# A change to a kernel

A Trainium2 kernel in Tile. Each change is traced through the code before it is run; then its result is given, and at the end why.

## The inputs

The reference program's inputs, by name, type and shape:

~~~text
x: float32 [16, 192, 56, 56]
L0_conv_Wk: float32 [192, 192]
L0_conv_Wv: float32 [192, 192]
L0_conv_Wr: float32 [192, 192]
L0_conv_Wo: float32 [192, 192]
L0_conv_ln_g: float32 [192]
L0_conv_ln_b: float32 [192]
L0_conv_w_decay: float32 [192]
L0_conv_u: float32 [192]
L1_conv_Wk: float32 [192, 192]
L1_conv_Wv: float32 [192, 192]
L1_conv_Wr: float32 [192, 192]
L1_conv_Wo: float32 [192, 192]
L1_conv_ln_g: float32 [192]
L1_conv_ln_b: float32 [192]
L1_conv_w_decay: float32 [192]
L1_conv_u: float32 [192]
L2_conv_Wk: float32 [192, 192]
L2_conv_Wv: float32 [192, 192]
L2_conv_Wr: float32 [192, 192]
L2_conv_Wo: float32 [192, 192]
L2_conv_ln_g: float32 [192]
L2_conv_ln_b: float32 [192]
L2_conv_w_decay: float32 [192]
L2_conv_u: float32 [192]
L3_conv_conv_w: float32 [192, 384]
L3_conv_conv_b: float32 [192]
L3_conv_bn_gamma: float32 [192]
L3_conv_bn_beta: float32 [192]
L3_conv_bn_mean: float32 [192]
L3_conv_bn_var: float32 [192]
~~~

## The kernel

This version passes the check below. Parts that the changes do not touch are left out, as marked.

~~~python
from contextlib import ExitStack
import numpy as np
import concourse.bass as bass
import concourse.tile as tile
from concourse import mybir
from concourse._compat import with_exitstack
F32 = mybir.dt.float32
I32 = mybir.dt.int32
AF = mybir.ActivationFunctionType
ALU = mybir.AluOpType
P = 128
C = 192
H = 56
W = 56
T = H * W
CH = 224
NCH = T // CH
WCOLS = 448
SHIFT = 2 * W
NEG_INF = -1e38
EPS = 1e-5
NLAYERS = 3
TABLES = "natural_log_exp_and_others"
L = 448
NL = T // L
FCOLS = 640
GCOLS = 576
# ... lines 28 to 37 left out
def general_path(ctx: ExitStack, tc: tile.TileContext, x, wproj, wconv, wconst, ones, vecs, out):
    nc = tc.nc
    V, S, G, PE = nc.vector, nc.scalar, nc.gpsimd, nc.tensor
    npairs = x.shape[0] // 2
    const = ctx.enter_context(tc.tile_pool(name="const", bufs=1))
    big = ctx.enter_context(tc.tile_pool(name="big", bufs=3))
    work = ctx.enter_context(tc.tile_pool(name="work", bufs=20))
    half = ctx.enter_context(tc.tile_pool(name="half", bufs=4))
    small = ctx.enter_context(tc.tile_pool(name="small", bufs=2))
    psum = ctx.enter_context(tc.tile_pool(name="psum", bufs=3, space=bass.MemoryType.PSUM))
    psvar = ctx.enter_context(tc.tile_pool(name="psvar", bufs=1, space=bass.MemoryType.PSUM))
    AC = slice(0, 3, 2)
    ngen = [0]
    def name(s):
        ngen[0] += 1
        return f"{s}_{ngen[0]}"
# ... lines 54 to 56 left out
        return psum.tile([P, 3, 256], F32, tag="ps", name=name(s))
# ... lines 58 to 67 left out
        xt = big.tile([P, 3, T], F32, tag="big", name=name("x"))
# ... lines 69 to 76 left out
    gmat = const.tile([P, WCOLS], F32, tag="gmat", name="gmat")
    cmat = const.tile([P, WCOLS], F32, tag="cmat", name="cmat")
# ... lines 79 to 96 left out
    def project(ps, terms, n):
        last = len(terms) - 1
        for j in (0, 2):
            rows = slice(0, 64) if j == 0 else slice(64, P)
            for i, (w, r) in enumerate(terms):
                PE.matmul(ps[:, j, :n], w[:, 0:P], r(slice(0, P), j), start=(i == 0), stop=False)
                PE.matmul(ps[:, j, :n], w[rows, C : C + P], r(rows, 1), start=False, stop=(i == last))
            if j == 0:
                for i, (w, r) in enumerate(terms):
                    PE.matmul(ps[:, 1, :n], w[:, C + P : WCOLS], r(slice(0, P), 1), start=(i == 0), stop=False)
                    PE.matmul(ps[0:64, 1, :n], w[:, P:C], r(slice(0, P), 0), start=False, stop=(i == last))
                    PE.matmul(ps[64:P, 1, :n], w[:, P:C], r(slice(0, P), 2), start=False, stop=(i == last))
    def of(t):
        return lambda rows, j: t[rows, j, :]
# ... lines 111 to 119 left out
        wo = wsb[l][3]
        bt = small.tile([P, 3, 1], F32, tag="s3", name=name("lnb"))
# ... lines 122 to 124 left out
        ps = pstile("pswob")
        project(ps, [(wo, of(bt))], 1)
        wob = const.tile([P, 2], F32, tag=f"wob{l}", name=f"wob{l}")
# ... lines 128 to 143 left out
    params = [layer_params(l) for l in range(NLAYERS)]
    conv_inv, conv_bias = conv_params()
    def new_stats():
        return small.tile([P, 3, NCH, 6], F32, tag="stats", name=name("stats"))
# ... lines 148 to 150 left out
    def group_norm(stats):
        mv = small.tile([P, 3, 2], F32, tag="mv", name=name("mv"))
        for j in range(3):
            V.bn_aggr(mv[:, j, :], stats[:, j, :, :].rearrange("p c s -> p (c s)"))
        ps = pstile("psgm")
        project(ps, [(gmat, lambda rows, j: mv[rows, j, 0:1])], 1)
        nm = small.tile([P, 3, 1], F32, tag="nm", name=name("nm"))
        V.tensor_scalar(nm, ps[:, :, 0:1], -1.0, None, ALU.mult)
        t = small.tile([P, 3, 1], F32, tag="gt", name=name("gt"))
        V.tensor_add(t, mv[:, :, 0:1], nm)
        V.tensor_mul(t, t, t)
        V.tensor_add(t, t, mv[:, :, 1:2])
        ps = pstile("psgv")
        project(ps, [(gmat, of(t))], 1)
        rstd = small.tile([P, 3, 1], F32, tag="rstd", name=name("rstd"))
        tc.keep_in_program_order(S.activation(rstd, ps[:, :, 0:1], AF.Sqrt, bias=eps))
        V.reciprocal(rstd, rstd)
        return nm, rstd
# ... lines 169 to 174 left out
        todo = []
# ... lines 176 to 179 left out
        for step in range(len(todo) + max(lag for _, lag in stages)):
# ... lines 181 to 184 left out
        w, nw, u, _ = prm
# ... lines 186 to 191 left out
        def scan(s, key, init, data0, data1, op0, op1):
            t = wtile(key, CH + 1)
            if s.prev is None:
                G.memset(t[:, :, first : first + 1], init)
                start = t[:, :, first : first + 1]
            else:
                start = getattr(s.prev, key)[:, :, last : last + 1]
                G.tensor_copy(t[:, :, first : first + 1], start)
            for j in range(3):
                V.tensor_tensor_scan(
                    t[:, j, after][:, order], data0(j), data1[:, j, :][:, order], start[:, j, :], op0, op1
                )
            setattr(s, key, t)
# ... lines 205 to 222 left out
            v_ps = pstile("vps")
# ... lines 224 to 227 left out
            s.den = wtile("den")
# ... lines 229 to 247 left out
        _, _, _, wob = prm = params[l]
        wk, wv, wr, wo = wsb[l]
        nm, rstd = group_norm(stats)
# ... lines 251 to 253 left out
        new = new_stats()
# ... lines 255 to 257 left out
            kps = pstile("kps")
            project(kps, [(wk, of(s.xn))], CH)
            S.activation(k[:, :, s.cols], kps[:, :, :CH], AF.Copy)
        weights, sums, inverse, minus_y = wkv_stages(prm, k, wv, True)
# ... lines 262 to 270 left out
            rps = pstile("rps")
            project(rps, [(wr, of(s.xn))], CH)
            s.sg = wtile("sg")
# ... lines 274 to 281 left out
        weights, sums, inverse, minus_y = wkv_stages(prm, k, wv, False)
# ... lines 283 to 292 left out
            sq = wtile("sq")
            G.tensor_mul(sq, s.hc, s.hc)
            vp = psvar.tile([P, 2, 512], F32, tag="var", name=name("var"))
# ... lines 296 to 309 left out
            ops = pstile("ops")
# ... lines 311 to 326 left out
    def graph_conv(pr, xt, xn, nm, rstd):
        for c in range(NCH):
            normalize(xn[:, :, c * CH : (c + 1) * CH], xt, c, nm, rstd)
        for c in range(NCH):
            lo = c * CH
            cols = slice(lo, lo + CH)
            m, ml = wtile("m"), wtile("ml")
# ... lines 334 to 345 left out
            ps = pstile("cv")
            project(ps, [(wcx, lambda rows, j: xn[rows, j, cols]), (wcj, of(m))], CH)
            g = wtile("g")
            def gelu(js, i):
                S.activation(
                    g[:, js, :], ps[:, js, :CH], AF.Gelu,
                    bias=conv_bias[:, i : i + 1], scale=conv_inv[:, i : i + 1],
# ... lines 353 to 358 left out
    for pr in range(npairs):
        xt = x_cur
        stats = new_stats()
        for c in range(NCH):
            chunk_stats(stats, xt, c)
        for l in range(NLAYERS):
            stats = wkv_layer(l, xt, stats)
        nm, rstd = group_norm(stats)
        xn = big.tile([P, 3, T], F32, tag="big", name=name("xn"))
        if pr + 1 < npairs:
            x_cur = load_x(pr + 1)
        graph_conv(pr, xt, xn, nm, rstd)
@with_exitstack
def fast_path(ctx: ExitStack, tc: tile.TileContext, flag, x, wproj, wfold, wcfold, wconst, wgroup, sums, picks, vecs, out):
    nc = tc.nc
    V, S, G, PE = nc.vector, nc.scalar, nc.gpsimd, nc.tensor
    npairs = x.shape[0] // 2
    const = ctx.enter_context(tc.tile_pool(name="fconst", bufs=1))
# ... lines 377 to 387 stand in the diff
        ngen[0] += 1
        return f"{s}_{ngen[0]}"
    free = [f"slot{i}" for i in range(NSLOTS)]
    class Slot:
        def __init__(self, what):
            self.tag = free.pop(0)
            self.full = keep.tile([P, 3, L + 2], F32, tag=self.tag, name=name(what))
            self.t = self.full[:, :, 0:L]
        def give(self):
            free.append(self.tag)
    def bank(s):
        return psum.tile([P, 512], F32, tag="ps", name=name(s))
    def stile(s, n=1):
        return small.tile([P, 3, n], F32, tag=s, name=name(s))
    def by_channel(fn):
        fn(AC, 0)
        fn(slice(1, 2), 1)
    def column(j):
        return slice(j % 2, j % 2 + 1)
    def load_chunk(run, c):
        s = Slot("x")
        if run.l == 0:
            b0, b1 = 2 * run.pr, 2 * run.pr + 1
            cols = slice(c * L, (c + 1) * L)
            nc.sync.dma_start(s.t[:, 0, :], x[b0, 0:P, cols])
            nc.sync.dma_start(s.t[LO, 1, :], x[b0, P:C, cols])
            nc.sync.dma_start(s.t[HI, 1, :], x[b1, P:C, cols])
            nc.sync.dma_start(s.t[:, 2, :], x[b1, 0:P, cols])
        else:
            nc.sync.dma_start(s.t, run.src[c])
        return s
    vec = const.tile([P, NVEC, 2], F32, tag="vec", name="fvec")
    nc.scalar.dma_start(vec, vecs)
    gmat = const.tile([P, GCOLS], F32, tag="gmat", name="fgmat")
    nc.scalar.dma_start(gmat, wgroup)
    ones = const.tile([P, 3, 32], F32, tag="sums", name="fsums")
    nc.scalar.dma_start(ones, sums)
    pick = const.tile([P, 3, P], F32, tag="picks", name="fpicks")
# ... lines 426 to 435 left out
    def packed(w):
        return lambda j, k: {
            (0, 0): w[:, 0:P], (2, 0): w[:, 0:P],
            (0, 1): w[LO, C : C + P], (2, 1): w[HI, C : C + P],
            (1, 1): w[:, C + P : WCOLS], (1, 0): w[:, P:C], (1, 2): w[:, P:C],
        }[j, k]
    def folded(w):
        return lambda j, k: {
            (0, 0): w[:, 0:P], (2, 0): w[:, C : C + P],
            (0, 1): w[LO, 2 * C : 2 * C + P], (2, 1): w[HI, 2 * C : 2 * C + P],
            (1, 1): w[:, 2 * C + P : FCOLS], (1, 0): w[:, P:C], (1, 2): w[:, C + P : 2 * C],
        }[j, k]
    def full_rows(w):
        return lambda j, k: {
            (0, 0): w[:, 0:P], (2, 0): w[:, 0:P],
# ... lines 451 to 475 stand in the diff
        return lambda rows, j: t[rows, j, :]
    NCHK = 3 * NL + 12
    ok = const.tile([P, NCHK], F32, tag="ok", name="fok")
    G.memset(ok, 1.0)
    limit = const.tile([P, NCHK], F32, tag="limit", name="flimit")
    G.memset(limit[:, 0 : 3 * NL + 3], SUM_MAX)
    G.memset(limit[:, 3 * NL + 3 : 3 * NL + 9], -EDGE_MIN)
    G.memset(limit[:, 3 * NL + 9 : NCHK], 0.0)
    def require(cols, value, bound, op):
        t = small.tile([P, cols.stop - cols.start], F32, tag=f"t{cols.stop - cols.start}", name=name("req"))
# ... lines 486 to 492 left out
    def layer_params(l):
# ... lines 494 to 500 left out
        S.activation(dec, w, AF.Exp, scale=-1.0)
        for j in range(3):
            S.activation(edge[:, j, :], w[:, column(j)], AF.Exp, scale=-float(T))
            S.activation(grow[:, j, :], w[:, column(j)], AF.Exp, scale=float(T))
        G.tensor_scalar(edge, edge, -1.0, None, ALU.mult)
        uw = small.tile([P, 2], F32, tag="p2", name=name("uw"))
        V.tensor_sub(uw, vec[:, b + U_, :], w)
        require(slice(0, 2), uw, UW_MIN, ALU.is_ge)
        require(slice(0, 2), uw, UW_MAX, ALU.is_le)
        S.activation(cc, uw, AF.Exp)
        V.tensor_scalar(cc, cc, -1.0, None, ALU.add)
        wo = wos[l]
        bt = stile("lnb")
# ... lines 514 to 520 stand in the diff
        V.tensor_scalar(wo[:, 0:C], wo[:, 0:C], vec[:, b + GAMMA_, 0:1], None, ALU.mult)
        V.tensor_scalar(wo[:, C:WCOLS], wo[:, C:WCOLS], vec[:, b + GAMMA_, 1:2], None, ALU.mult)
        rest = small.tile([P, C], F32, tag="rest", name=name("rest"))
        V.tensor_copy(rest[:, 0:P], wo[:, C : C + P])
# ... lines 525 to 531 stand in the diff
        V.tensor_copy(wo[HI, C + P + 64 : WCOLS], ps[1][HI, P:C])
        return dec, cc, edge, grow, wob, packed(wo)
    def conv_params():
        inv = const.tile([P, 2], F32, tag="inv", name="finv")
        cb = const.tile([P, 2], F32, tag="cb", name="fcb")
        tmp = const.tile([P, 2], F32, tag="cbt", name="fcbt")
        S.activation(inv, vec[:, BNV, :], AF.Sqrt, bias=eps)
# ... lines 539 to 544 left out
    conv_inv, conv_bias = conv_params()
    cslot = Slot("cmat")
    cmat = cslot.t[:, 0, :]
    nc.scalar.dma_start(cmat, wconst[1])
# ... lines 549 to 596 stand in the diff
            run.weights = kv, None
        else:
            nc.sync.dma_start(kv, wfold[run.l, :, 0:2, :])
# ... lines 600 to 634 stand in the diff
            )
        return s
    def save(run, key, s, col):
        run.carry[key] = stile("c" + key)
        if key == "q":
            S.activation(run.carry[key], s.t[:, :, col : col + 1], AF.Copy)
        else:
            G.tensor_copy(run.carry[key], s.t[:, :, col : col + 1])
    def bonus(run, dst, e, state):
# ... lines 644 to 688 stand in the diff
        den.give()
        if c in (0, NL - 1):
            edge, grow = params[run.l][2:4]
            chk = run.chk[:, 3 * NL : 3 * NL + 9].rearrange("p (k j o) -> p k j o", k=3, o=1)
            col = 0 if c == 0 else L - 1
# ... lines 694 to 762 stand in the diff
        chunk_stats(run.new, xs.t, c, h.t)
# ... lines 764 to 818 stand in the diff
        nc.sync.dma_start(out[b0, 0:P, cols], g.t[:, 0, :])
        nc.sync.dma_start(out[b0, P:C, cols], g.t[LO, 1, :])
        nc.sync.dma_start(out[b1, P:C, cols], g.t[HI, 1, :])
        nc.sync.dma_start(out[b1, 0:P, cols], g.t[:, 2, :])
# ... lines 823 to 932 stand in the diff
    PE.matmul(ps[0:32, 0:1], ones[:, 0, :], least, start=True, stop=True)
    V.tensor_scalar(flag, ps[0:1, 0:1], (P - 0.5) / C, None, ALU.is_lt)
def kernel_body(tc: tile.TileContext, x, wproj, wconv, wconst, ones, vecs, wfold, wcfold, wgroup, sums, picks, out):
    with tc.tile_pool(name="flag", bufs=1) as pool:
# ... lines 937 to 939 left out
        with tc.If(again > 0):
            general_path(tc, x, wproj, wconv, wconst, ones, vecs, out)
# ... lines 942 to 960 left out
def _lay_out(inputs):
# ... lines 962 to 978 left out
    ones = np.full((P, P), 1.0 / C, np.float32)
# ... lines 980 to 985 left out
def kernel(**inputs):
# ... lines 987 to 991 left out
    for key, a in _lay_out(inputs).items():
        a = np.ascontiguousarray(a)
        arrays[f"in_{key}_dram"] = a
        args.append(nc.dram_tensor(f"in_{key}_dram", a.shape, mybir.dt.from_np(a.dtype), kind="ExternalInput").ap())
    args.append(nc.dram_tensor("out_0_dram", (shape[0], C, T), F32, kind="ExternalOutput").ap())
# ... lines 997 to 1000 left out
~~~

## The check

Each version is built for the chip and then run in the instruction-level simulator with its race detector on. The run must end, and the outputs must be finite and agree with the reference within bounds. A version can fail by a data race, a semaphore race, a deadlock, NaN or inf, wrong values, a read of memory that it has not written, or a refusal by the build. The simulator fills memory that was never written with NaN and refuses most reads of bytes that still belong to an earlier tile. Tile gives a tile its slot at its first write; tiles of one tag take their slots in the order in which the code first writes them, while other ready work may be reordered; a deadlock over slots is found when the kernel is built. The race detector takes semaphore waits and drains, with what follows from them, as order. Queue order serves between TensorE's matmuls and transposes, except in the row-tile case below; on another engine it does not order a compute instruction's write after an earlier compute instruction's read, whatever the distance. It also counts as data races, when nothing orders them, two engines on one PSUM bank and 32-partition quadrant, reads included; two matmuls from different row tiles of one tiling mode into one bank and quadrant; and two Pool instructions in which different Q7 cores both read or both write the same 16 partitions, the cores being counted from each operand's start partition. A wait on an engine's compute instruction covers its earlier compute instructions. Most reads of SBUF or PSUM bytes last written under another tensor's name are refused, padding included.

## Change 1, to the kernel above

~~~diff
--- before.py
+++ after.py
@@ -377,11 +377,12 @@
     wpool = ctx.enter_context(tc.tile_pool(name="fweights", bufs=2))
     keep = ctx.enter_context(tc.tile_pool(name="fkeep", bufs=1))
     row = ctx.enter_context(tc.tile_pool(name="frow", bufs=2))
-    small = ctx.enter_context(tc.tile_pool(name="fsmall", bufs=3))
+    small = ctx.enter_context(tc.tile_pool(name="fsmall", bufs=4))
     dram = ctx.enter_context(tc.tile_pool(name="fdram", bufs=1, space=bass.MemoryType.DRAM))
     psum = ctx.enter_context(tc.tile_pool(name="fpsum", bufs=7, space=bass.MemoryType.PSUM))
     psconst = ctx.enter_context(tc.tile_pool(name="fpsconst", bufs=1, space=bass.MemoryType.PSUM))
     AC = slice(0, 3, 2)
+    ORDER = (0, 2, 1)
     LO, HI = slice(0, 64), slice(64, P)
     ngen = [0]
     def name(s):
@@ -451,25 +452,21 @@
             (0, 1): w[:, C : C + P], (2, 1): w[:, C + P : C + 2 * P],
             (1, 1): w[:, C + 2 * P : GCOLS], (1, 0): w[:, P:C], (1, 2): w[:, P:C],
         }[j, k]
-    def project(ps, terms, n):
-        last = len(terms) - 1
-        for i, (w, r) in enumerate(terms):
-            PE.matmul(ps[0][:, :n], w(0, 0), r(slice(0, P), 0), start=(i == 0), stop=False)
-            PE.matmul(ps[2][:, :n], w(2, 0), r(slice(0, P), 2), start=(i == 0), stop=False)
-            PE.matmul(ps[0][:, :n], w(0, 1), r(LO, 1), start=False, stop=(i == last))
-            PE.matmul(ps[2][:, :n], w(2, 1), r(HI, 1), start=False, stop=(i == last))
-        project_rest(ps[1], terms, n)
-    def project_rest(ps, terms, n):
-        last = len(terms) - 1
-        for i, (w, r) in enumerate(terms):
-            PE.matmul(ps[:, :n], w(1, 1), r(slice(0, P), 1), start=(i == 0), stop=False)
-            PE.matmul(ps[LO, :n], w(1, 0), r(slice(0, P), 0), start=False, stop=(i == last))
-            PE.matmul(ps[HI, :n], w(1, 2), r(slice(0, P), 2), start=False, stop=(i == last))
+    def project(ps, w, r, n, start=True, stop=True):
+        PE.matmul(ps[0][:, :n], w(0, 0), r(slice(0, P), 0), start=start, stop=False)
+        PE.matmul(ps[2][:, :n], w(2, 0), r(slice(0, P), 2), start=start, stop=False)
+        PE.matmul(ps[0][:, :n], w(0, 1), r(LO, 1), start=False, stop=stop)
+        PE.matmul(ps[2][:, :n], w(2, 1), r(HI, 1), start=False, stop=stop)
+        project_rest(ps[1], w, r, n, start, stop)
+    def project_rest(ps, w, r, n, start=True, stop=True):
+        PE.matmul(ps[:, :n], w(1, 1), r(slice(0, P), 1), start=start, stop=False)
+        PE.matmul(ps[LO, :n], w(1, 0), r(slice(0, P), 0), start=False, stop=stop)
+        PE.matmul(ps[HI, :n], w(1, 2), r(slice(0, P), 2), start=False, stop=stop)
     def project_small(ps, w, r, n):
         for j in (0, 2):
             PE.matmul(ps[:, j * n : j * n + n], w(j, 0), r(slice(0, P), j), start=True, stop=False)
             PE.matmul(ps[:, j * n : j * n + n], w(j, 1), r(slice(0, P), 1), start=False, stop=True)
-        project_rest(ps[:, n : 2 * n], [(w, r)], n)
+        project_rest(ps[:, n : 2 * n], w, r, n)
     def banks(s):
         return [bank(s) for _ in range(3)]
     def of(t):
@@ -514,7 +511,7 @@
         for j in range(3):
             V.tensor_copy(bt[:, j, :], vec[:, b + BETA_, column(j)])
         ps = banks("pswob")
-        project(ps, [(packed(wo), of(bt))], 1)
+        project(ps, packed(wo), of(bt), 1)
         wob = const.tile([P, 2], F32, tag=f"wob{l}", name=f"fwob{l}")
         V.tensor_copy(wob[:, 0:1], ps[0][:, 0:1])
         V.tensor_copy(wob[:, 1:2], ps[1][:, 0:1])
@@ -525,7 +522,7 @@
         V.tensor_copy(rest[LO, P:C], wo[LO, C + P : C + P + 64])
         V.tensor_copy(rest[HI, P:C], wo[HI, C + P + 64 : WCOLS])
         ps = banks("psctr")
-        project(ps, [(packed(cmat), lambda rows, j: rest[rows, :] if j == 1 else wo[rows, 0:C])], C)
+        project(ps, packed(cmat), lambda rows, j: rest[rows, :] if j == 1 else wo[rows, 0:C], C)
         V.tensor_copy(wo[:, 0:C], ps[0][:, 0:C])
         V.tensor_copy(wo[:, C : C + P], ps[1][:, 0:P])
         V.tensor_copy(wo[LO, C + P : C + P + 64], ps[1][LO, P:C])
@@ -549,48 +546,63 @@
     params = [layer_params(l) for l in range(NLAYERS)]
     cslot.give()
     class Run:
-        def __init__(self, pr, l, stats, src, first):
+        def __init__(self, pr, l, stats, src=None, first=None):
             self.pr, self.l, self.stats, self.src = pr, l, stats, src
-            self.xa, self.xb = {}, {}
+            self.xa, self.xb, self.xz = {}, {}, {}
             if first is not None:
                 self.xa[0] = first
             self.begun = False
+            self.bias, self.carry, self.ps = {}, {}, {}
+            self.ek, self.ekv, self.h, self.den, self.sg, self.rs = {}, {}, {}, {}, {}, {}
+            self.m, self.ml = {}, {}
     def new_stats():
         return small.tile([P, 2, 3, NL], F32, tag="stats", name=name("stats"))
     def chunk_stats(stats, xt, c, junk):
-        for j in range(3):
+        for j in ORDER:
             S.activation(junk[:, j, :], xt[:, j, :], AF.Identity, accum_out=stats[:, 0, j, c : c + 1])
             S.activation(junk[:, j, :], xt[:, j, :], AF.Square, accum_out=stats[:, 1, j, c : c + 1])
-    def group_norm(run):
+    def norm_sums(run):
         mv = small.tile([P, 2, 3], F32, tag="mv", name=name("mv"))
         V.tensor_reduce(mv, run.stats, mybir.AxisListType.X, ALU.add)
-        ps = bank("psg")
-        project_small(ps, full_rows(gmat), lambda rows, j: mv[rows, :, j], 2)
-        m = ps[:, 0:6].rearrange("p (j s) -> p j s", s=2)
-        nm = stile("nm")
+        run.ps["g"] = bank("psg")
+        project_small(run.ps["g"], full_rows(gmat), lambda rows, j: mv[rows, :, j], 2)
+    def norm_var(run):
+        m = run.ps["g"][:, 0:6].rearrange("p (j s) -> p j s", s=2)
+        nm = run.nm = stile("nm")
         V.tensor_scalar(nm, m[:, :, 0:1], -1.0 / T, None, ALU.mult)
-        t = stile("gt")
         m2 = stile("m2")
         V.tensor_mul(m2, nm, nm)
-        var = stile("var")
+        var = run.var = stile("var")
         V.scalar_tensor_tensor(var, m[:, :, 1:2], 1.0 / T, m2, ALU.mult, ALU.subtract)
         V.tensor_scalar(var, var, EPS, None, ALU.add)
-        rstd = stile("rstd")
+        rstd = run.rstd = stile("rstd")
         S.activation(rstd, var, AF.Ln)
         S.activation(rstd, rstd, AF.Exp, scale=-0.5)
         run.chk = small.tile([P, NCHK], F32, tag="chk", name=name("chk"))
         mean_check = run.chk[:, 3 * NL + 9 : NCHK].rearrange("p (j o) -> p j o", o=1)
         V.scalar_tensor_tensor(mean_check, var, -MEAN_MAX, m2, ALU.mult, ALU.add)
-        V.tensor_mul(t, rstd, rstd)
-        V.tensor_mul(t, t, var)
-        V.tensor_scalar(t, t, -0.5, 1.5, ALU.mult, ALU.add)
-        V.tensor_mul(rstd, rstd, t)
-        return nm, rstd
     def fold(eng, w, rstd):
         eng.tensor_scalar(w[:, :, 0:C], w[:, :, 0:C], rstd[:, 0, :], None, ALU.mult)
         eng.tensor_scalar(w[:, :, C : 2 * C], w[:, :, C : 2 * C], rstd[:, 2, :], None, ALU.mult)
         eng.tensor_scalar(w[:, :, 2 * C : FCOLS], w[:, :, 2 * C : FCOLS], rstd[:, 1, :], None, ALU.mult)
-    def load_weights(run):
+    def norm_fold(run):
+        rstd, t = run.rstd, stile("gt")
+        V.tensor_mul(t, rstd, rstd)
+        V.tensor_mul(t, t, run.var)
+        V.tensor_scalar(t, t, -0.5, 1.5, ALU.mult, ALU.add)
+        V.tensor_mul(rstd, rstd, t)
+        w, wr = run.weights
+        if run.l == NLAYERS:
+            V.tensor_sub(w[:, 0, :], w[:, 0, :], w[:, 1, :])
+        fold(V, w, rstd)
+        run.w = [folded(w[:, 0, :]), folded(w[:, 1, :])]
+        if run.l < NLAYERS:
+            fold(G, wr, rstd)
+            run.w.append(folded(wr[:, 0, :]))
+            run.new = new_stats()
+        run.begun = True
+    norms = []
+    def begin_later(run):
         kv = wpool.tile([P, 2, FCOLS], F32, tag="kv", name=name("wkv"))
         if run.l == NLAYERS:
             nc.sync.dma_start(kv, wcfold)
@@ -600,35 +612,42 @@
             r = wpool.tile([P, 1, FCOLS], F32, tag="r", name=name("wr"))
             nc.sync.dma_start(r, wfold[run.l, :, 2:3, :])
             run.weights = kv, r
-    def begin(run):
-        run.begun = True
-        run.nm, rstd = group_norm(run)
-        w, wr = run.weights
-        if run.l == NLAYERS:
-            V.tensor_sub(w[:, 0, :], w[:, 0, :], w[:, 1, :])
-        fold(V, w, rstd)
-        run.w = [folded(w[:, 0, :]), folded(w[:, 1, :])]
-        if run.l == NLAYERS:
-            run.bias = stile("cvb")
+        norms.extend((part, run) for part in (norm_sums, norm_var, norm_fold))
+    def gap():
+        if norms:
+            part, run = norms.pop(0)
+            part(run)
+    def begin_now(run):
+        while not run.begun:
+            gap()
+    def load_ahead(unit):
+        if unit is None:
             return
-        fold(G, wr, rstd)
-        run.w.append(folded(wr[:, 0, :]))
-        run.bias, run.carry = {}, {}
-        run.new = new_stats()
-        run.ek, run.ekv, run.h, run.den, run.sg, run.rs = {}, {}, {}, {}, {}, {}
-    def product(run, what, w, xs, first, sign=1.0):
-        ps = banks(what)
+        kind, run, c = unit
+        chunks = {"A": run.xa, "C": run.xa, "B": run.xb, "Z": run.xz}[kind]
+        if c not in chunks and (kind, c) != ("B", NL - 1):
+            chunks[c] = load_chunk(run, c)
+        if kind == "C" and c not in run.xb:
+            ring = run.xb[c] = Slot("ring")
+            nc.sync.dma_start(ring.t[:, :, 0:SHIFT], run.src[(c - 1) % NL][:, :, L - SHIFT : L])
+            nc.sync.dma_start(ring.t[:, :, SHIFT : 2 * SHIFT], run.src[(c + 1) % NL][:, :, 0:SHIFT])
+    def product(run, what, w, xs, first, eng, sign=1.0):
+        ps = run.ps[what] = banks(what)
         n = L + 1 if first else L
-        project(ps, [(w, lambda rows, j: xs.full[rows, j, 0:n])], n)
+        if first:
+            G.tensor_copy(xs.full[:, :, L : L + 1], run.nm)
+        project(ps, w, lambda rows, j: xs.full[rows, j, 0:n], n)
         if first:
             b = run.bias[what] = stile(what)
-            for j in range(3):
-                V.tensor_scalar(b[:, j, :], ps[j][:, L : L + 1], sign, None, ALU.mult)
-        return ps, run.bias[what]
+            for j in ORDER:
+                if eng is S:
+                    S.activation(b[:, j, :], ps[j][:, L : L + 1], AF.Identity, scale=sign)
+                else:
+                    V.tensor_copy(b[:, j, :], ps[j][:, L : L + 1])
     def scan(run, key, data, order, first, last):
         dec = params[run.l][0]
         s = Slot(key)
-        for j in range(3):
+        for j in ORDER:
             init = 0.0 if first else run.carry[key][:, j, :]
             V.tensor_tensor_scan(
                 s.t[:, j, order], dec[:, column(j)].to_broadcast([P, L]), data.t[:, j, order], init, ALU.mult, ALU.add
@@ -644,45 +663,40 @@
         cc = params[run.l][1]
         by_channel(lambda js, i: V.scalar_tensor_tensor(
             dst.t[:, js, :], e.t[:, js, :], cc[:, i : i + 1], state.t[:, js, :], ALU.mult, ALU.add))
-    def invert(s):
-        S.activation(s.t, s.t, AF.Ln)
-        S.activation(s.t, s.t, AF.Exp, scale=-1.0)
     AHEAD, BACK = slice(0, L, 1), slice(None, None, -1)
-    def a_load(run, c):
-        if c not in run.xa:
-            run.xa[c] = load_chunk(run, c)
     def a_keys(run, c):
-        xs = run.xa[c]
-        if c == 0:
-            G.tensor_copy(xs.full[:, :, L : L + 1], run.nm)
-        ps, b = product(run, "kps", run.w[0], xs, c == 0)
-        e = run.ek[c] = Slot("ek")
-        for j in range(3):
-            S.activation(e.t[:, j, :], ps[j][:, 0:L], AF.Exp, bias=b[:, j, :])
-    def a_q(run, c):
-        q = scan(run, "q", run.ek[c], AHEAD, c == 0, c == NL - 1)
-        save(run, "q", q, L - 1)
-        den = run.den[c] = Slot("den")
-        bonus(run, den, run.ek[c], q)
-        q.give()
-        invert(den)
+        product(run, "k", run.w[0], run.xa[c], c == 0, S)
+        ps, e = run.ps["k"], Slot("ek")
+        run.ek[c] = e
+        for j in ORDER:
+            S.activation(e.t[:, j, :], ps[j][:, 0:L], AF.Exp, bias=run.bias["k"][:, j, :])
     def a_values(run, c):
         xs = run.xa.pop(c)
-        ps, b = product(run, "vps", run.w[1], xs, c == 0)
+        product(run, "v", run.w[1], xs, c == 0, V)
         if c == NL - 1:
             run.xb[c] = xs
         else:
             xs.give()
-        e = run.ekv[c] = Slot("ekv")
-        for j in range(3):
+    def a_ekv(run, c):
+        e, ps, b = Slot("ekv"), run.ps["v"], run.bias["v"]
+        run.ekv[c] = e
+        for j in ORDER:
             V.scalar_tensor_tensor(e.t[:, j, :], ps[j][:, 0:L], b[:, j, :], run.ek[c].t[:, j, :], ALU.add, ALU.mult)
+    def a_q(run, c):
+        run.den[c] = scan(run, "q", run.ek[c], AHEAD, c == 0, c == NL - 1)
+        save(run, "q", run.den[c], L - 1)
     def a_p(run, c):
-        p = scan(run, "p", run.ekv[c], AHEAD, c == 0, c == NL - 1)
+        run.h[c] = scan(run, "p", run.ekv[c], AHEAD, c == 0, c == NL - 1)
         if c < NL - 1:
-            save(run, "p", p, L - 1)
-        run.h[c] = Slot("h")
-        bonus(run, run.h[c], run.ekv[c], p)
-        p.give()
+            save(run, "p", run.h[c], L - 1)
+    def a_den(run, c):
+        bonus(run, run.den[c], run.ek[c], run.den[c])
+    def a_num(run, c):
+        bonus(run, run.h[c], run.ekv[c], run.h[c])
+    def ln(s):
+        S.activation(s.t, s.t, AF.Ln)
+    def exp_minus(s):
+        S.activation(s.t, s.t, AF.Exp, scale=-1.0)
     def a_y(run, c):
         den = run.den.pop(c)
         G.tensor_mul(run.h[c].t, run.h[c].t, den.t)
@@ -694,69 +708,80 @@
             G.tensor_mul(chk[:, 1 if c == 0 else 2], run.ek[c].t[:, :, col : col + 1], edge)
             if c == NL - 1:
                 G.tensor_mul(chk[:, 0], run.carry["q"], grow)
-    def b_load(run, c):
-        if c not in run.xb:
-            run.xb[c] = load_chunk(run, c)
-    def b_q(run, c):
-        q = scan(run, "q", run.ek[c], BACK, c == NL - 1, c == 0)
-        if c > 0:
-            save(run, "q", q, 0)
-        bonus(run, run.ek[c], run.ek[c], q)
-        q.give()
-        invert(run.ek[c])
     def b_gate(run, c):
-        xs = run.xb[c]
-        if c == NL - 1:
-            G.tensor_copy(xs.full[:, :, L : L + 1], run.nm)
-        ps, b = product(run, "rps", run.w[2], xs, c == NL - 1, -1.0)
+        product(run, "r", run.w[2], run.xb[c], c == NL - 1, S, -1.0)
+        ps, b = run.ps["r"], run.bias["r"]
         sg = run.sg[c] = Slot("sg")
-        for j in range(3):
+        for j in ORDER:
             at = j * NL + c
             S.activation(
                 sg.t[:, j, :], ps[j][:, 0:L], AF.Exp, bias=b[:, j, :], scale=-1.0, accum_out=run.chk[:, at : at + 1]
             )
+    def b_sigmoid(run, c):
+        sg = run.sg[c]
         S.activation(sg.t, sg.t, AF.Ln, bias=1.0)
-        S.activation(sg.t, sg.t, AF.Exp, scale=-1.0)
+        exp_minus(sg)
+    def b_q(run, c):
+        run.q = scan(run, "q", run.ek[c], BACK, c == NL - 1, c == 0)
+        if c > 0:
+            save(run, "q", run.q, 0)
+    def b_den(run, c):
+        bonus(run, run.ek[c], run.ek[c], run.q)
+        run.q.give()
+        ln(run.ek[c])
+        exp_minus(run.ek[c])
     def b_p(run, c):
-        p = scan(run, "p", run.ekv[c], BACK, c == NL - 1, c == 0)
+        run.p = scan(run, "p", run.ekv[c], BACK, c == NL - 1, c == 0)
         if c > 0:
-            save(run, "p", p, 0)
-        bonus(run, run.ekv[c], run.ekv[c], p)
-        p.give()
+            save(run, "p", run.p, 0)
+    def b_num(run, c):
+        bonus(run, run.ekv[c], run.ekv[c], run.p)
+        run.p.give()
     def b_mix(run, c):
-        y, h, sg = run.ekv.pop(c), run.h[c], run.sg.pop(c)
-        G.tensor_mul(y.t, y.t, run.ek[c].t)
-        G.tensor_add(h.t, h.t, y.t)
-        G.tensor_mul(h.t, h.t, sg.t)
+        y, h, sg, den = run.ekv.pop(c), run.h[c], run.sg.pop(c), run.ek[c]
+        for j in ORDER:
+            G.tensor_mul(y.t[:, j, :], y.t[:, j, :], den.t[:, j, :])
+            G.tensor_add(h.t[:, j, :], h.t[:, j, :], y.t[:, j, :])
+            G.tensor_mul(h.t[:, j, :], h.t[:, j, :], sg.t[:, j, :])
         y.give()
         sg.give()
-    def b_norm(run, c):
+    def b_squares(run, c):
+        h, sq = run.h[c].t, run.ek[c].t
+        for j in ORDER:
+            S.activation(sq[:, j, :], h[:, j, :], AF.Square)
+    def b_sums(run, c):
         h, sq = run.h[c].t, run.ek.pop(c)
-        S.activation(sq.t, h, AF.Square)
-        st = bank("st")
-        parts = ((h, 0, 1), (h, 2, 2), (sq.t, 0, 1), (sq.t, 2, 2))
-        for i, (t, a, _) in enumerate(parts):
-            PE.matmul(st[32 * i : 32 * i + 32, :L], ones[:, 0, :], t[:, a, :], start=True, stop=False)
-        for i, (t, _, b) in enumerate(parts):
-            PE.matmul(st[32 * i : 32 * i + 32, :L], ones[:, b, :], t[:, 1, :], start=False, stop=True)
+        st = run.ps["st"] = bank("st")
+        for a, t in ((0, h), (2, sq.t)):
+            for i in (0, 1):
+                PE.matmul(st[32 * (a + i) : 32 * (a + i) + 32, :L], ones[:, 0, :], t[:, 2 * i, :], start=True, stop=False)
+            for i in (0, 1):
+                PE.matmul(st[32 * (a + i) : 32 * (a + i) + 32, :L], ones[:, 1 + i, :], t[:, 1, :], start=False, stop=True)
         sq.give()
-        rs = run.rs[c] = row.tile([P, L], F32, tag="rs", name=name("rs"))
+    def b_rs1(run, c):
+        rs, st = row.tile([P, L], F32, tag="rs", name=name("rs")), run.ps["st"]
+        run.rs[c] = rs
         S.activation(rs[HI, :], st[LO, :L], AF.Square)
+    def b_rs2(run, c):
+        rs, st = run.rs[c], run.ps["st"]
         V.tensor_sub(rs[HI, :], st[HI, :L], rs[HI, :])
         S.activation(rs[HI, :], rs[HI, :], AF.Ln, bias=eps4[HI, :])
         S.activation(rs[HI, :], rs[HI, :], AF.Exp, scale=-0.5)
+    def b_spread(run, c):
+        rs = run.rs.pop(c)
+        ps = run.ps["rsb"] = banks("rsb")
+        for j, rows in ((0, slice(64, 96)), (2, slice(96, P)), (1, HI)):
+            PE.matmul(ps[j][:, :L], pick[rows, j, :], rs[rows, :], start=True, stop=True)
     def b_scale(run, c):
-        h, rs = run.h[c].t, run.rs.pop(c)
-        for j in range(3):
-            ps = bank("rsb")
-            PE.matmul(ps[:, :L], pick[HI, j, :], rs[HI, :], start=True, stop=True)
-            V.tensor_mul(h[:, j, :], h[:, j, :], ps[:, :L])
+        h, ps = run.h[c].t, run.ps["rsb"]
+        for j in ORDER:
+            V.tensor_mul(h[:, j, :], h[:, j, :], ps[j][:, :L])
     def b_out(run, c):
-        wob, wo = params[run.l][4:6]
-        h, xs = run.h.pop(c), run.xb.pop(c)
-        ps = banks("ops")
-        project(ps, [(wo, of(h.t))], L)
-        for j in range(3):
+        run.ps["o"] = banks("ops")
+        project(run.ps["o"], params[run.l][5], of(run.h[c].t), L)
+    def b_x(run, c):
+        wob, ps, h, xs = params[run.l][4], run.ps["o"], run.h.pop(c), run.xb.pop(c)
+        for j in ORDER:
             xj = xs.t[:, j, :]
             V.scalar_tensor_tensor(xj, ps[j][:, 0:L], wob[:, column(j)], xj, ALU.add, ALU.add)
         nc.sync.dma_start(run.dst[c], xs.t)
@@ -764,55 +789,59 @@
         h.give()
         if c == 0:
             require_all(run.chk, slice(0, NCHK))
-            run.first = xs
+            nxt = run.follow
+            nxt.stats, nxt.src = run.new, run.dst
+            nxt.xa[0] = xs
+            begin_later(nxt)
         else:
             xs.give()
-    def c_load(run, c):
-        if c not in run.xa:
-            run.xa[c] = load_chunk(run, c)
-        ring = run.xb[c] = Slot("ring")
-        nc.sync.dma_start(ring.t[:, :, 0:SHIFT], run.src[(c - 1) % NL][:, :, L - SHIFT : L])
-        nc.sync.dma_start(ring.t[:, :, SHIFT : 2 * SHIFT], run.src[(c + 1) % NL][:, :, 0:SHIFT])
-    def c_max(run, c):
+    def c_rows(run, c):
         xs, ring = run.xa[c], run.xb.pop(c)
+        m, xt = Slot("m"), xs.t
+        run.m[c] = m
+        E = L - SHIFT
         if c == 0:
             G.tensor_copy(xs.full[:, :, L : L + 1], run.nm)
-        xt = xs.t
-        m, ml = Slot("m"), Slot("ml")
-        run.m, run.ml = m, ml
-        E = L - SHIFT
+            G.tensor_copy(m.full[:, :, L : L + 1], run.nm)
         V.tensor_max(m.t[:, :, 0:SHIFT], ring.t[:, :, 0:SHIFT], xt[:, :, SHIFT : 2 * SHIFT])
         V.tensor_max(m.t[:, :, SHIFT:E], xt[:, :, 0 : E - SHIFT], xt[:, :, 2 * SHIFT : L])
         V.tensor_max(m.t[:, :, E:L], xt[:, :, E - SHIFT : E], ring.t[:, :, SHIFT : 2 * SHIFT])
         ring.give()
-        for j in range(3):
+    def c_columns(run, c):
+        m, xt, ml = run.m[c].t, run.xa[c].t, Slot("ml")
+        run.ml[c] = ml
+        for j in ORDER:
             xr = xt[:, j, :].rearrange("p (r w) -> p r w", w=W)
             mr = ml.t[:, j, :].rearrange("p (r w) -> p r w", w=W)
             V.tensor_max(mr[:, :, 2 : W - 2], xr[:, :, 0 : W - 4], xr[:, :, 4:W])
             V.tensor_max(mr[:, :, 0:2], xr[:, :, W - 2 : W], xr[:, :, 2:4])
             V.tensor_max(mr[:, :, W - 2 : W], xr[:, :, W - 4 : W - 2], xr[:, :, 0:2])
-        V.tensor_max(m.t, m.t, ml.t)
-        V.tensor_max(m.t, m.t, xt)
+        V.tensor_max(ml.t, ml.t, xt)
+        V.tensor_max(m, m, ml.t)
+    def c_product(run, c, half):
+        n = L + 1 if c == 0 else L
+        if half == 0:
+            run.ps["c"] = banks("cv")
+        s = (run.xa if half == 0 else run.m)[c]
+        project(run.ps["c"], run.w[half], lambda rows, j: s.full[rows, j, 0:n], n, half == 0, half == 1)
+        if half == 1:
+            run.m.pop(c).give()
+    def c_end(run, c, more):
+        xs, g, ps = run.xa.pop(c), run.ml.pop(c), run.ps["c"]
         if c == 0:
-            G.tensor_copy(m.full[:, :, L : L + 1], run.nm)
-    def c_out(run, c):
-        xs, m, g = run.xa.pop(c), run.m, run.ml
-        n = L + 1 if c == 0 else L
-        ps = banks("cv")
-        project(ps, [(w, lambda rows, j, t=t: t.full[rows, j, 0:n]) for w, t in ((run.w[0], xs), (run.w[1], m))], n)
-        m.give()
-        if c == 0:
-            for j in range(3):
+            run.bias["c"] = stile("cvb")
+            for j in ORDER:
                 V.tensor_scalar(
-                    run.bias[:, j, :], ps[j][:, L : L + 1], conv_inv[:, column(j)], conv_bias[:, column(j)],
+                    run.bias["c"][:, j, :], ps[j][:, L : L + 1], conv_inv[:, column(j)], conv_bias[:, column(j)],
                     ALU.mult, ALU.add,
                 )
-        for j in range(3):
-            tc.keep_in_program_order(S.activation(
-                g.t[:, j, :], ps[j][:, 0:L], AF.Gelu, bias=run.bias[:, j, :], scale=conv_inv[:, column(j)]
-            ))
-        tc.keep_in_program_order(S.preload_act_table_set(TABLES))
-        V.tensor_add(g.t, g.t, xs.t)
+        for j in ORDER:
+            S.activation(
+                g.t[:, j, :], ps[j][:, 0:L], AF.Gelu, bias=run.bias["c"][:, j, :], scale=conv_inv[:, column(j)]
+            )
+        if not more:
+            S.preload_act_table_set(TABLES)
+        G.tensor_add(g.t, g.t, xs.t)
         xs.give()
         b0, b1 = 2 * run.pr, 2 * run.pr + 1
         cols = slice(c * L, (c + 1) * L)
@@ -823,110 +852,259 @@
         g.give()
         if c == NL - 1:
             require_all(run.chk, slice(3 * NL + 9, NCHK))
-    def z_load(run, c):
-        run.xz[c] = load_chunk(run, c)
     def z_stats(run, c):
         xs = run.xz.pop(c)
         chunk_stats(run.stats, xs.t, c, xs.t)
         xs.give()
-    def ahead_of(run):
-        nxt = Run(run.pr, run.l + 1, run.new, run.dst, run.first)
+    chains = []
+    for pr in range(npairs):
+        runs = [Run(pr, 0, new_stats() if pr < 2 else None)]
+        for l in range(NLAYERS):
+            runs[-1].follow = Run(pr, l + 1, None)
+            runs[-1].dst = [dram.tile([P, 3, L], F32, tag=f"x{pr}_{l}_{c}", name=name("xd")) for c in range(NL)]
+            runs.append(runs[-1].follow)
+        chains.append(runs)
+    def front(run):
+        return [("C" if run.l == NLAYERS else "A", run, c) for c in range(NL)]
+    streams = [[r for runs in chains[s::2] for r in runs] for s in range(min(2, npairs))]
+    steps = [[None, u, None] for u in front(streams[0][0])]
+    todo = [streams[0][1:], list(streams[1]) if len(streams) > 1 else []]
+    ready = [streams[0][0], None]
+    turn = 0
+    while ready[turn] is not None:
+        run, other = ready[turn], 1 - turn
         units = []
-        if nxt.l < NLAYERS:
-            units = [[("A", nxt, c)] for c in range(NL)]
-            return units, nxt
-        units = [[("C", nxt, c)] for c in range(NL)]
-        pr = run.pr + 2
-        if pr >= npairs:
-            return units, None
-        more, fresh = start_of(pr)
+        ready[other] = None
+        while todo[other]:
+            r = todo[other].pop(0)
+            units += front(r)
+            if r.l < NLAYERS:
+                ready[other] = r
+                break
+        steps.append([("B", run, NL - 1), None, None])
+        for c in reversed(range(NL - 1)):
+            steps.append([("B", run, c), units.pop(0) if units else None, None])
+        steps += [[None, u, None] for u in units]
+        if len(streams) == 1 or ready[other] is None:
+            units = []
+            while todo[turn]:
+                r = todo[turn].pop(0)
+                units += front(r)
+                if r.l < NLAYERS:
+                    ready[turn] = r
+                    break
+            else:
+                ready[turn] = None
+            steps += [[None, None, None]] + [[None, u, None] for u in units]
+        else:
+            turn = other
+    at = {(u[1].pr, u[1].l, u[2]): i for i, (_, u, _) in enumerate(steps) if u is not None}
+    for pr in range(1, npairs):
         for c in range(NL):
-            units[c] += more[c]
-        return units + more[NL:], fresh
-    def start_of(pr):
-        run = Run(pr, 0, new_stats(), None, None)
-        run.xz = {}
-        return [[("Z", run, c)] for c in range(NL)] + [[("A", run, c)] for c in range(NL)], run
-    LOADS = {"A": a_load, "C": c_load, "Z": z_load}
-    pending, loaded, weighted = [], set(), set()
-    def prefetch(back, units):
-        for kind, run, c in units:
-            if (kind, run, c) not in loaded:
-                loaded.add((kind, run, c))
-                LOADS[kind](run, c)
-            if kind in "AC" and run not in weighted:
-                weighted.add(run)
-                load_weights(run)
-        if back is not None:
-            b_load(*back)
-    def step(back, units, back_next, units_next):
-        prefetch(back, units)
-        late = list(pending)
-        pending.clear()
-        for kind, run, c in units:
-            if kind in "AC" and not run.begun:
-                begin(run)
-        ua = [(run, c) for kind, run, c in units if kind == "A"]
-        uc = [(run, c) for kind, run, c in units if kind == "C"]
-        uz = [(run, c) for kind, run, c in units if kind == "Z"]
-        for u in ua:
-            a_keys(*u)
-        if back:
-            b_q(*back)
-        for u in late:
-            b_norm(*u)
-        prefetch(back_next, units_next)
-        for u in ua:
-            a_q(*u)
-        for u in uc:
-            c_max(*u)
-        if back:
-            b_gate(*back)
-        for u in late:
-            b_scale(*u)
-        if back:
-            b_p(*back)
-            b_mix(*back)
-            pending.append(back)
-        for u in late:
-            b_out(*u)
-        for u in ua:
-            a_values(*u)
-            a_p(*u)
-            a_y(*u)
-        for u in uc:
-            c_out(*u)
-        for u in uz:
-            z_stats(*u)
-    def play(steps):
-        for i, (back, units) in enumerate(steps):
-            nxt = steps[i + 1] if i + 1 < len(steps) else (None, [])
-            step(back, units, *nxt)
-    streams = [start_of(s) for s in range(min(2, npairs))]
-    tc.keep_in_program_order(S.preload_act_table_set(TABLES))
-    units, run = streams[0]
-    play([(None, u) for u in units])
-    current, nextup = run, (streams[1] if len(streams) > 1 else ([], None))
-    while current is not None:
-        run, (units, other) = current, nextup
-        run.dst = [dram.tile([P, 3, L], F32, tag=f"x{run.pr}_{run.l}_{c}", name=name("xd")) for c in range(NL)]
-        steps = [((run, NL - 1), [])]
-        units = list(units)
-        for c in reversed(range(NL - 1)):
-            steps.append(((run, c), units.pop(0) if units else []))
-        steps += [(None, u) for u in units]
-        play(steps)
-        if pending and (other is None):
-            step(None, [], None, [])
-        if other is not None and pending:
-            raise AssertionError("a backward half that has not ended")
-        follow, fresh = ahead_of(run)
-        if other is None:
-            play([(None, u) for u in follow])
-            current, nextup = fresh, ([], None)
+            steps[at[pr - 1, 0, c]][2] = ("Z", chains[pr][0], c)
+    starts = {}
+    for pr in range(npairs):
+        counted = at[pr - 1, 0, NL - 1] + 1 if pr > 0 else 0
+        starts.setdefault(max(counted, at[pr, 0, 0] - 2), []).append(chains[pr][0])
+    def end_of_norm(l, *between):
+        b_rs1(*l)
+        for fn in between:
+            fn()
+        b_rs2(*l)
+    def keys_ahead(nfront):
+        if nfront is not None:
+            begin_now(nfront[1])
+            if nfront[0] == "A":
+                a_keys(*nfront[1:])
+    def both(b, f, late, tardy, nback, nfront):
+        kind, a = f[0], f[1:]
+        load_ahead(nback)
+        b_q(*b)
+        b_den(*b)
+        if late and not tardy:
+            b_spread(*late)
+            b_scale(*late)
+            b_out(*late)
+        b_sigmoid(*b)
+        b_p(*b)
+        if kind == "C":
+            c_rows(*a)
+            c_columns(*a)
+        b_num(*b)
+        b_mix(*b)
+        if kind == "A":
+            a_values(*a)
+        if late and not tardy:
+            b_x(*late)
+        load_ahead(nfront)
+        if kind == "A":
+            a_ekv(*a)
+        if late and tardy:
+            b_squares(*late)
+            b_sums(*late)
+            end_of_norm(late)
+        if nback is not None:
+            b_gate(*nback[1:])
+        if kind == "A":
+            a_q(*a)
+            gap()
+            if late and tardy:
+                b_spread(*late)
+                b_scale(*late)
+                b_out(*late)
+            a_p(*a)
+            gap()
+            b_squares(*b)
+            b_sums(*b)
+            a_den(*a)
+            den = a[0].den[a[1]]
+            if late and tardy:
+                b_x(*late)
+            ln(den)
+            end_of_norm(b, lambda: exp_minus(den))
+            a_num(*a)
+            a_y(*a)
+            gap()
         else:
-            current, nextup = other, (follow, fresh)
-    play([(None, u) for u in nextup[0]])
+            if late and tardy:
+                b_spread(*late)
+                b_scale(*late)
+                b_out(*late)
+            c_product(*a, 0)
+            b_squares(*b)
+            b_sums(*b)
+            c_product(*a, 1)
+            if late and tardy:
+                b_x(*late)
+            end_of_norm(b)
+            c_end(*a, False)
+            gap()
+            gap()
+            gap()
+        keys_ahead(nfront)
+        return False
+    def forward_alone(f, late, tardy, nback, nfront):
+        kind, a = f[0], f[1:]
+        load_ahead(nback)
+        if kind == "C":
+            c_rows(*a)
+        else:
+            a_values(*a)
+            if nfront is not None and nfront[1].begun and nfront[0] == "A":
+                load_ahead(nfront)
+                keys_ahead(nfront)
+                nfront = None
+        if late and tardy:
+            b_squares(*late)
+            b_sums(*late)
+            end_of_norm(late)
+        if kind == "A":
+            a_q(*a)
+            a_den(*a)
+            gap()
+            ln(a[0].den[a[1]])
+            exp_minus(a[0].den[a[1]])
+            a_ekv(*a)
+            gap()
+        else:
+            c_columns(*a)
+            c_product(*a, 0)
+        if late:
+            b_spread(*late)
+            b_scale(*late)
+        if nback is not None:
+            b_gate(*nback[1:])
+        if late:
+            b_out(*late)
+        if kind == "A":
+            a_p(*a)
+            gap()
+            a_num(*a)
+            a_y(*a)
+        else:
+            c_product(*a, 1)
+            c_end(*a, nfront is not None and nfront[0] == "C" and not late)
+            gap()
+            gap()
+            gap()
+        load_ahead(nfront)
+        if late:
+            b_x(*late)
+        keys_ahead(nfront)
+    def backward_alone(b, late, tardy, nback, nfront):
+        load_ahead(nback)
+        load_ahead(nfront)
+        if late and tardy:
+            b_squares(*late)
+            b_sums(*late)
+            end_of_norm(late)
+        b_q(*b)
+        gap()
+        b_den(*b)
+        gap()
+        b_sigmoid(*b)
+        b_p(*b)
+        gap()
+        b_num(*b)
+        b_mix(*b)
+        if late:
+            b_spread(*late)
+            b_scale(*late)
+            b_out(*late)
+            b_x(*late)
+        if nback is not None:
+            b_gate(*nback[1:])
+        keys_ahead(nfront)
+    def neither(late, tardy, nback, nfront):
+        if late and tardy:
+            b_squares(*late)
+            b_sums(*late)
+            end_of_norm(late)
+        if late:
+            b_spread(*late)
+            b_scale(*late)
+            b_out(*late)
+            b_x(*late)
+        load_ahead(nback)
+        load_ahead(nfront)
+        if nback is not None:
+            b_gate(*nback[1:])
+        keys_ahead(nfront)
+    with tc.manual_schedule(engines={PE.engine, V.engine, S.engine, G.engine, nc.sync.engine}):
+        S.preload_act_table_set(TABLES)
+        first = chains[0][0]
+        for c in range(NL):
+            load_ahead(("Z", first, c))
+        for c in range(NL):
+            z_stats(first, c)
+        load_ahead(steps[0][1])
+        late, tardy = None, False
+        for i, (b, f, z) in enumerate(steps):
+            nback, nfront, _ = steps[i + 1] if i + 1 < len(steps) else (None, None, None)
+            for run in starts.get(i, ()):
+                begin_later(run)
+            if i == 0:
+                begin_now(first)
+                keys_ahead(f)
+            if z is not None:
+                if z[1].stats is None:
+                    z[1].stats = new_stats()
+                load_ahead(z)
+            if b and f:
+                both(b[1:], f, late, tardy, nback, nfront)
+                late, tardy = b[1:], False
+            elif f:
+                forward_alone(f, late, tardy, nback, nfront)
+                late = None
+            elif not b:
+                neither(late, tardy, nback, nfront)
+                late = None
+            else:
+                backward_alone(b[1:], late, tardy, nback, nfront)
+                late, tardy = b[1:], True
+            if z is not None:
+                z_stats(*z[1:])
+        assert late is None
     least = small.tile([P, 1], F32, tag="least", name="fleast")
     V.tensor_reduce(least, ok, mybir.AxisListType.X, ALU.min)
     ps = bank("psok")
~~~

### Trace

1. The hunks in order.
 - Pools: `fsmall` goes from 3 to 4 buffers, and `ORDER = (0, 2, 1)` is new.
 - `project`/`project_rest`: one term per call, with `start`/`stop` as arguments.
 - The two parameter calls (`pswob`, `psctr`) use the new signature.
 - `Run`, `norm_sums`/`norm_var`/`norm_fold`: the norm is cut into three parts queued in `norms`. `stats`, `chk`, `nm` and the `psg` bank live longer.
 - `begin_later`, `gap`, `begin_now`, `load_ahead`: weight tiles `kv`, `r` (2 buffers) and slot loads.
 - Stage functions `a_*`, `b_*`, `c_*`: banks are held in `run.ps`, `p` and `q` become `h` and `den` in place, and `b_spread` uses rows 64:96 and 96:128.
 - Scheduler: a `steps` list, four step bodies, and `tc.manual_schedule` over PE, V, S, G and sync.

2. Accumulation in `project`. `c_product(…, 0)` runs with `start=True, stop=False`; half 1 with `start=False, stop=True`. Is a group cleared between the halves? The matmuls between them go to `st`, `rsb` or `o`, which are other tiles and so other banks. Within `ps[1]` the order is a full write, then LO and HI quadrants, then the same without start. `ps[0]` sees only the full and LO row tiles, `ps[2]` only full and HI. No bank receives both LO and HI row tiles in one group.

3. `b_spread`: `for j, rows in ((0, slice(64, 96)), (2, slice(96, P)), (1, HI))`. Two 32-row tiles differ, but each writes its own `ps[j]`. The Trainium skill's tensor-engine page allows tile positions at 0/32/64/96. Are the dropped rows needed? In `b_sums`, block `a + i` holds h for 0 and 1, squares for 2 and 3, so rows 64:96 describe plane 0 (plus its half of plane 1) and 96:128 plane 2. The contents of `picks` are left out; a correct old result needs plane 0 to ignore rows 96:128, and the other way round. The `ones[:, 1 + i, :]` index equals the old 1, 2, 1, 2.

4. PSUM banks: 7 under tag `ps`, with issue in program order. Can an eighth be asked for?
 - `both`, kind A, ordinary: `rsb` 3 are read by `b_scale`; `o` 3 stay until `b_x`; `v` 3 until `a_ekv`. That is 6. `b_x` and `a_ekv` both precede `b_gate`'s 3.
 - Kind A, tardy: `v` is read before `st`, `r` is read inside `b_gate`, then `o` 3, `st` 1: 4. `k` comes after `b_x`.
 - Kind C, tardy: `o` 3, `cv` 3, `st` 1: 7. Is a `psg` alive here? The previous step is `backward_alone`, whose three gaps and `begin_now(nfront[1])` leave none of the C run's three parts undone. No other run starts there, since chain 2 and those after it start two steps before their first A unit. So 7 holds.
 - `forward_alone`, kind A: `v` 3, early `k` 3, `psg` 1: 7. Kind C: `cv` 3 with `rsb` or `o` 3.
 The count reaches 7 and never 8. Slots come from a free pool, so a long-held `psg` blocks only itself.

5. Slots from `free`; `NSLOTS` is left out. The old peak is in `step` at `b_p`: 18 (`ek`, `ekv`, `h`), pending `h` and `xs`, A's `ek`, `den`, `xa`, B's `xb`, `sg`, two prefetches, `p`: 28, so at least 28 exist.
 New first `both` step after B6 alone: 18; late `h`, `ek`, `xs`; A0's `ek`, `xa`; `xb`, `sg`: 25. With Z 26, `load_ahead(nback)` 27, `b_q` 28, back to 27, `b_p` 28, then 27, `b_mix` 25, `a_values` 24, `load_ahead(nfront)` 25, `a_ekv` 26, `b_sums` 25, `b_gate` 26, `a_q` 27, `a_p` 28. A middle step enters at 24, or 25 with Z, and peaks at 27. The peak equals the old one.

6. Use after `give()`. `run.q.give()` follows `save` and `bonus`; `h.give()` follows `chunk_stats(run.new, xs.t, c, h.t)`; `m` is given after half 1; `ml` stays as `g`. `b_x` at c = 0 keeps `xs` as `nxt.xa[0]`. Every last access precedes the next owner's first write in program order, so no wait points forward.

7. Weight tiles, 2 each, loaded on the in-order sync queue. At `b_x(0)` of R, `begin_later(nxt)` needs a third `r`: R's last reader, `b_gate(0)`, ran a step earlier. `kv` of R ended with its `a_values(6)`. With C units present, chain 2 starts at step C5/B0 and holds the second `kv`. In step C6, `c_product(*a, 1)` comes before `b_x(*late)`, so the C run's `kv` has had its last read when the third is asked for. No cycle.

8. Readiness of reads. For pair 1, Z runs in steps 0 to 6; `starts` is max(7, 6) = 7, after all seven columns. `run.src` is set in `b_x(0)`, at least one step before `load_ahead` for A0 or C0. `xb[6]` is set by `a_values` at A6, before `b_gate(*nback[1:])`. Column L is filled by `G.tensor_copy(xs.full[:, :, L : L + 1], run.nm)` in `product`, and for C by the two copies in `c_rows`, with `nm` ready because `keys_ahead` calls `begin_now`.

9. Small tiles, 4 per tag. Stats for pair 2 are counted during pair 1's first forward pass and held until chain 0 ends. With them live the two streams' `new` tiles, one freed by `norm_sums`: 3. `cq`: both old carries plus a new one, 3. `chk`: at most one per live run, and chain 2's is written after the ended layer run's last need is near: 3 or 4. These fit given a free pool. The added space is one copy of small tags, the largest printed being `rest` at 768 bytes; the whole total cannot be formed.

10. Values. `a_den` computes ek·cc + q in place over `q`, after `save` reads it; Tile orders that WAR. `a_ekv` reads `ek` before B alters it. The `r` bias is −1 × column L, with scale −1. `a_y` at c = 6 reads `run.carry["q"]` before B6 replaces it. `c_columns` takes the same maxima in another order. In `b_rs1`/`b_rs2`, S reads quadrants 0 and 1 and V reads 2 and 3 of `st`.

11. Engine order. `b_squares` overwrites `ek` on S after Pool's reads in `b_mix`; `fold(G, …)` and `b_mix` cover all 128 partitions from partition 0, so each Q7 core keeps its own partitions. Cross-engine and same-engine dependencies get Tile's semaphores, except between TensorE's own matmuls, which keep queue order; manual order changes only the queue order.

12. Forecast. No certain fault appears. The riskiest points are the exact fits: 7 banks in `both` and 28 slots in the first tardy step. The first is closed by `r` being read inside `b_gate` and `rsb` by `b_scale` before `o` and `cv` are asked for, the second by the old peak of 28. What remains open is unseen: `NSLOTS` beyond that bound, the contents of `picks`, and builder behaviour under `manual_schedule`. A pass is expected.

Verdict before the run: it passes the check (chance of passing: 75 in 100).

### Result

The version passed the check. It also gave the right result on a Trainium2 chip.

## Why change 1 passed

A near version read memory that it had not written, or went out of bounds:

~~~text
RuntimeError: Attempt to read data for sbuf tensor stats_60_320 (id: 53) accessed memory that's partially uninitialized
~~~

From that version to this one:

~~~diff
--- before.py
+++ after.py
@@ -1,3 +1,2 @@
-STEP=[0];LIVE=[];PEAK=[0]
 from contextlib import ExitStack
 import numpy as np
@@ -393,11 +392,9 @@
     class Slot:
         def __init__(self, what):
-            LIVE.append(what); PEAK[0]=max(PEAK[0],len(LIVE)); self.what=what
-            if not free: print('LIVE',sorted(LIVE), STEP); raise SystemExit
             self.tag = free.pop(0)
             self.full = keep.tile([P, 3, L + 2], F32, tag=self.tag, name=name(what))
             self.t = self.full[:, :, 0:L]
         def give(self):
-            free.append(self.tag); LIVE.remove(self.what)
+            free.append(self.tag)
     def bank(s):
         return psum.tile([P, 512], F32, tag="ps", name=name(s))
@@ -410,5 +407,5 @@
         return slice(j % 2, j % 2 + 1)
     def load_chunk(run, c):
-        s = Slot(f"x{run.pr}.{run.l}.{c}")
+        s = Slot("x")
         if run.l == 0:
             b0, b1 = 2 * run.pr, 2 * run.pr + 1
@@ -908,5 +905,6 @@
     starts = {}
     for pr in range(npairs):
-        starts.setdefault(max(0, at[pr, 0, 0] - 2), []).append(chains[pr][0])
+        counted = at[pr - 1, 0, NL - 1] + 1 if pr > 0 else 0
+        starts.setdefault(max(counted, at[pr, 0, 0] - 2), []).append(chains[pr][0])
     def end_of_norm(l, *between):
         b_rs1(*l)
@@ -1083,5 +1081,4 @@
         late, tardy = None, False
         for i, (b, f, z) in enumerate(steps):
-            STEP[0]=(i,b and (b[0],b[1].pr,b[1].l,b[2]),f and (f[0],f[1].pr,f[1].l,f[2]),z and z[2])
             nback, nfront, _ = steps[i + 1] if i + 1 < len(steps) else (None, None, None)
             for run in starts.get(i, ()):
~~~

The easiest place to break was the early start of the second pair's norm. `norm_sums` reduces all of `run.stats`, while column c is written by `z_stats(*z[1:])` at the end of step c. A0 to A6 of the first run fill steps 0 to 6, step 7 is the lone B6, and `at[1, 0, 0]` is 8.

The near version used `max(0, at[pr, 0, 0] - 2)`, which is 6. At step 6 `begin_later` queues the norm, and the first `gap()` in `forward_alone` reduces all seven columns before that step's `z_stats` writes the last one. Tile can only order a read after writes already in the program. The refused `stats_60_320` as "partially uninitialized" fits this; the message names the tensor, so that the missing part is column 6 is likely.

The passing version has `counted = at[pr - 1, 0, NL - 1] + 1`, which is 7. The norm then starts in the step after the last column. The deciding rule comes from the check and the message: for most reads, this one included, every byte read must have been written earlier in program order.

The trace in hindsight. The forecast was right. Step 8 decided it: it took `starts` as max(7, 6) = 7 and set that against Z in steps 0 to 6, which is exactly what the near version lacks.

Step 7 is false in "R's last reader, `b_gate(0)`, ran a step earlier": `b_gate(0)` runs in the B1 step and `b_x(0)` in the step after B0, so two steps earlier; its conclusion stands.

Recounts of step 4 (7 banks) and of the new peak in step 5 (28 slots) hold. Step 5 is false in that the old peak is 28 and equals the new one, and step 12 repeats it. In the old step that pairs B5 with C0 and Z0, `b_p` finds 18, the pending `h` and `xs`, C0's `xa`, `m` and `ml`, B5's `xb` and `sg`, Z0's chunk, and the prefetched `xb`, `xa`, `ring` and Z1's chunk; with `p` that is 31. At least 31 slots therefore exist, so 28 is no exact fit and the conclusion stands. Step 3 rested on unprinted `picks`, and step 9 left "3 or 4" `chk` tiles open. The pass settles these for the inputs that were run.

To carry over. When a consumer is moved ahead in a hand-ordered schedule, compute the step of its first read and the step of the last write of every column it reduces, including whether that write stands at the end of its step.
